# A change to a kernel

A Trainium2 kernel in raw Bass. Each change is traced through the code before it is run; then its result is given, and at the end why.

## The inputs

From the reference program:

~~~python
kernel_name = 'mk_macaron_d2_jaxref_r8_5f0de3'
~~~

The reference program's inputs, by name, type and shape:

~~~text
L0_attn_tokens: float32 [4, 512, 128]
L0_attn_norm_w: float32 [128]
L0_attn_Wq: float32 [128, 1024]
L0_attn_Wkv: float32 [128, 2048]
L0_attn_Wout: float32 [1024, 128]
L0_attn_Wg: float32 [128, 16]
L0_ffn_W1: float32 [512, 128]
L0_ffn_b1: float32 [512]
L0_ffn_W2: float32 [128, 512]
L0_ffn_b2: float32 [128]
L1_attn_ln_gamma: float32 [128]
L1_attn_ln_beta: float32 [128]
L1_attn_w_qkv: float32 [3072, 128]
L1_attn_w_out: float32 [128, 1024]
L1_attn_b_out: float32 [128]
L1_ffn_Wg: float32 [128, 8]
L1_ffn_bg: float32 [8]
L1_ffn_W1: float32 [8, 128, 512]
L1_ffn_W2: float32 [8, 512, 128]
L1_ffn_W3: float32 [8, 128, 512]
~~~

## The kernel

This version passes the check below. Parts that the changes do not touch are left out, as marked.

~~~python
import math
from contextlib import ExitStack
import concourse.bass as bass
from concourse import mybir
from concourse.bass import ds
F32 = mybir.dt.float32
F16 = mybir.dt.float16
BF16 = mybir.dt.bfloat16
I32 = mybir.dt.int32
U32 = mybir.dt.uint32
ALU = mybir.AluOpType
ACT = mybir.ActivationFunctionType
AX = mybir.AxisListType
PHASES = ("ffn", "attn0", "ffn", "moe", "attn1", "moe")
def macaron_block(nc: bass.Bass, ins, out, phases):
    tokens = ins["L0_attn_tokens"]
    NB, SEQ, D = tokens.shape
    P = 128
    TOK = NB * SEQ
    NT = TOK // P
    TPB = SEQ // P
    CH = 512
    NCH = TOK // CH
    TPC = CH // P
    INNER = ins["L0_attn_Wq"].shape[1]
    HEADS = ins["L0_attn_Wg"].shape[1]
# ... lines 27 to 29 left out
    DFF = ins["L0_ffn_W1"].shape[0]
    FB = DFF // P
    EXPERTS, _, H = ins["L1_ffn_W1"].shape
    HB = H // P
    TOPK = 2
    ETILES = (TOPK * TOK + EXPERTS * (P - 1)) // P
    W_UP = 64.0
    LN_EPS = 1e-5
    RMS_EPS = 2.0 ** -23
    Q_UP = W_UP * DH ** -0.5
# ... lines 40 to 43 left out
    with ctx:
        def sb(name, shape, dt):
            return ctx.enter_context(nc.sbuf_tensor(name, shape, dt))
        def sem(name):
            return ctx.enter_context(nc.semaphore(name))
        X = sb("X", [P, NT, D], F32)
        XN = sb("XN", [P, NT, D], F32)
        XTh = sb("XTh", [P, TOK], F16)
        XTl = sb("XTl", [P, TOK], F16)
        T32 = sb("T32", [P, CH], F32)
# ... lines 54 to 59 left out
        onesh = sb("onesh", [P, P], F16)
        sel = sb("sel", [P, P], F16)
        before = sb("before", [P, P], F16)
        neghalf = sb("neghalf", [P, NT], F32)
        bst = sb("bst", [P, NT, 6], F32)
        mv = sb("mv", [P, NT, 2], F32)
# ... lines 66 to 72 stand in the diff
        gamma = sb("gamma", [P, 1], F32)
        beta = sb("beta", [P, 1], F32)
        bgate = sb("bgate", [P, EXPERTS], F32)
        F1 = sb("F1", [P, FB, P], F16)
        F2 = sb("F2", [P, FB, D], F16)
        fsm = sb("fsm", [P, 2, 4], F32)
# ... lines 79 to 86 left out
        WGh = sb("WGh", [P, HEADS], F16)
# ... lines 88 to 95 left out
        RGh = sb("RGh", [P, EXPERTS], F16)
        RGl = sb("RGl", [P, EXPERTS], F16)
        wg_in = sb("wg_in", [P, HEADS + EXPERTS], F32)
        logits = sb("logits", [P, NT, EXPERTS], F32)
# ... lines 100 to 106 stand in the diff
        token_1 = sb("token_1", [P, NT], F16)
        pad_row = sb("pad_row", [P, ETILES], F32)
# ... lines 109 to 115 left out
        def carve(shape, dt):
            size = math.prod(shape)
            words = size if dt in (F32, I32, U32) else size // 2
            at = used[0]
            used[0] += words
            assert used[0] <= ARENA, used[0]
            v = arena[:, at:at + words]
            if dt != F32:
                v = v.bitcast(dt)
            names = "abcdef"[:len(shape)]
            if len(shape) > 1:
                v = v.rearrange(f"p ({' '.join(names)}) -> p {' '.join(names)}",
# ... lines 128 to 140 stand in the diff
        QKh = carve([RING, 2, CH], F16)
        QKl = carve([RING, 2, CH], F16)
# ... lines 143 to 147 left out
        PL = carve([2, 2, PCOLS], F16)
# ... lines 149 to 180 left out
        cnt = carve([4, EXPERTS], F32)
        cum = carve([EXPERTS, EXPERTS], F32)
        tile_e8 = carve([ETILES, EXPERTS], F32)
# ... lines 184 to 191 left out
        YS = carve([YRING, D], F32)
        ps = ctx.enter_context(nc.psum_tensor("ps", [P, 8, CH], F32))
        x_rows = nc.dram_tensor("x_rows", (TOK, D), F32).ap()
# ... lines 195 to 200 stand in the diff
        s_w1_in = sem("w1_in")
        s_out_done = sem("out_done")
        s_const_pool = sem("const_pool")
        s_dve_step = sem("dve_step")
        s_pool_step = sem("pool_step")
        s_f_abs = sem("f_abs")
        s_f_sum = sem("f_sum")
        s_f_tern = sem("f_tern")
        s_f_tp = sem("f_tp")
        s_f_got = sem("f_got")
        s_wa_hi = sem("wa_hi")
# ... lines 212 to 219 left out
        s_ln_mv = sem("ln_mv")
        s_ln_rstd = sem("ln_rstd")
        s_ln_xn = sem("ln_xn")
        s_ln_tp = sem("ln_tp")
# ... lines 224 to 232 stand in the diff
        s_x_ffn = sem("x_ffn")
# ... lines 234 to 293 left out
            def step(ins):
                n[0] += 1
                ins.then_inc(chain, 1)
                eng.wait_ge(chain, n[0])
# ... lines 298 to 321 left out
        NORM_ORDER = ((0, 0), (0, 1), (0, 2), (0, 3), (1, 0), (1, 1), (1, 2), (1, 3), (2, 0), (3, 0), (2, 1), (3, 1),
                      (2, 2), (3, 2), (2, 3), (3, 3), (4, 0), (4, 1), (4, 2), (4, 3), (5, 0), (5, 1), (5, 2), (5, 3))
        NORM_NO = {nc_: i + 1 for i, nc_ in enumerate(NORM_ORDER)}
# ... lines 325 to 330 stand in the diff
        FILL = ({0: ("down", 0, 3), 2: ("turn", 1, 1), 3: ("turn", 1, 2), 4: ("turn", 1, 3), 5: ("gate", 0, 1),
                 6: ("gate", 0, 2), 7: ("gate", 0, 3), 13: ("turn", 2, 0), 18: ("down", 1, 0), 20: ("turn", 3, 0),
                 21: ("turn", 2, 1), 26: ("down", 1, 1), 27: ("route", 0, 0), 28: ("turn", 3, 1), 29: ("turn", 2, 2),
# ... lines 334 to 339 left out
        def fill(a, t):
            return FILL[a].get(t, (None, None, None))
        def fill_read(a, t):
            kind, n, c = fill(a, t)
# ... lines 344 to 350 stand in the diff
                return s_g_exp, c + 1
            return s_r_lg, NCH * n + c + 1
        def tp_bank(n, c):
            return TP_BANK.get((n, c), 1)
        def up_bank(f, c, k):
            if f == 0:
                return (6, 7, 0, 1)[k]
            return 4 + k if c == NCH - 1 else 1
# ... lines 359 to 362 left out
        def route_bank(m, c):
            return 0 if c == NCH - 1 or (m, c) == (0, 2) else 1
        def quarters(t):
            return (2 * t - 4, 2 * t - 3) if 2 <= t < 14 else ()
# ... lines 367 to 374 stand in the diff
        TURNS = ITEMS + LAGS[-1]
# ... lines 376 to 384 left out
        UNIT_AT = (0, CH, 2 * CH)
        UNIT_W = (CH, CH, 2 * P)
# ... lines 387 to 394 left out
        def second_weights(i):
            bank = ps[:, 1 + i % 4, :]
            if i < 6:
                h_, l_, up = ((WQh, WQl, Q_UP), (WKh, WKl, W_UP), (WVh, WVl, W_UP))[i // 2]
                c = CH * (i % 2)
                return h_[:, c:c + CH], l_[:, c:c + CH], bank, up
            c = 4 * (i - 6)
            return WOh[:, c:c + 4], WOl[:, c:c + 4], bank.rearrange("p (c n) -> p c n", c=4), W_UP
# ... lines 403 to 413 stand in the diff
            sp.dma_start(wg_in[:, HEADS:HEADS + EXPERTS], ins["L1_ffn_Wg"]).then_inc(s_wa_in[4], 16)
            for i, (src, hi, lo) in enumerate(experts):
                if i == 0:
                    sp.wait_ge(s_wa_lo, 2)
                elif i == 1:
                    sp.wait_ge(s_lo_pool, 2)
                else:
                    sp.wait_ge(s_lo_dve, 2 * (i - 1))
                    sp.wait_ge(s_lo_pool, 2 + 2 * (i - 1))
                if len(src.shape) == 4:
                    dst = stage[:, i % 2, :].rearrange("p (e c d) -> p e c d", e=4, c=HB)
                else:
                    dst = stage[:, i % 2, :].rearrange("p (e h) -> p e h", e=4)
# ... lines 427 to 448 left out
            for c in range(NCH):
                sp.wait_ge(s_x_moe, TOPK * (NCH + c + 1))
                sp.dma_start(x_out[:, TPC * c:TPC * (c + 1), :], X[:, TPC * c:TPC * (c + 1), :]).then_inc(s_out_done, 16)
            sp.wait_ge(s_out_done, 16 * NCH)
        @block.gpsimd
        def _(pool):
# ... lines 455 to 457 left out
            step(g.affine_select(out=ident[:], in_=ones32[:], pattern=[[-1, P]], compare_op=ALU.is_equal, fill=0.0,
# ... lines 459 to 488 stand in the diff
                g.tensor_tensor(lo, src, hi, ALU.subtract).then_inc(s_lo_pool, 1)
            def quarter_low(q):
                src, hi, lo = quarter(q)
                pool.wait_ge(s_e_up, 2 + q // 2 + 1)
                g.tensor_tensor(lo, src, hi, ALU.subtract).then_inc(s_lo_pool, 1)
# ... lines 494 to 516 stand in the diff
                       allow_small_or_imprecise_dtypes=True)
                g.iota(pad_row[:], pattern=[[P, ETILES]], base=TOPK * TOK + 1, channel_multiplier=1,
                       allow_small_or_imprecise_dtypes=True)
                step(g.memset(upto[:], 1.0))
                step(g.tensor_copy(row_no[:], T32[:, 0:P]))
                step(g.tensor_copy(tile_no[:], T32[:, 0:ETILES]))
# ... lines 523 to 547 stand in the diff
                    if s is not None:
                        j = ITEMS * a + s
                        b = s & 1
                        for u in range(3):
                            cols = slice(UNIT_AT[u], UNIT_AT[u] + UNIT_W[u])
                            if u == 0:
                                pool.wait_ge(s_ph_act, j + 1)
                            else:
                                pool.wait_ge(s_ex_p, 3 * j + u + 1)
                                g.tensor_copy(PH[:, b, :, cols], P32[:, :, cols]).then_inc(s_ph_pool, 1)
                                pool.wait_ge(s_ph_pool, 2 * j + u)
                            g.tensor_tensor(PL[:, b, :, cols], P32[:, :, cols], PH[:, b, :, cols], ALU.subtract
# ... lines 560 to 565 stand in the diff
                                quarter_low(q)
# ... lines 567 to 575 left out
            def moe(m):
                pool.wait_ge(s_r_index, m + 1)
                pool.wait_ge(s_x_rows, 16 * NCH * (m + 1))
                def gather(t):
                    if t >= XRING:
                        pool.wait_ge(s_xs_lo, ETILES * m + t - XRING + 1)
# ... lines 582 to 584 left out
                def scatter(t):
                    pool.wait_ge(s_y_sb, ETILES * m + t + 1)
                    g.indirect_dma_start(y_rows, bass.IndirectOffsetOnAxis(ap=row_i[:, 1, t:t + 1], axis=0),
                                         YS[:, t % YRING, :], None).then_inc(s_y_out[t % YRING], 16)
                for u in range(ETILES + OUT_LAG):
                    if u < ETILES:
                        gather(u)
                    if u >= OUT_LAG:
# ... lines 593 to 600 stand in the diff
            attention_set()
            base_add(4, 0, bout[:])
            attention(1)
            moe(1)
# ... lines 605 to 619 stand in the diff
                    ins_ = a_.activation(XN[:, t, :], X[:, t, :], ACT.Identity, scale=rstd[:, t:t + 1],
                                         bias=shift[:, t:t + 1])
                ins_.then_inc(s_ln_xn, 1)
            def turned_x(n, c):
                act.wait_ge(s_ln_tp, NORM_NO[n, c])
                o = XTh[:, c * CH:(c + 1) * CH]
                bank = ps[:, tp_bank(n, c), :]
                if n == 1:
                    ins_ = a_.activation(o, bank, ACT.Copy, scale=normw[:])
                elif n == 4:
                    ins_ = a_.activation(o, bank, ACT.Identity, scale=gamma[:], bias=beta[:])
# ... lines 631 to 650 stand in the diff
                              ps[:, gate_bank(c), 0:TPC * HEADS], ACT.Exp, scale=-1.0 / W_UP).then_inc(s_g_exp, 1)
            def head_high(i):
                _, src, hi, _, up = heads[i]
                act.wait_ge(s_wa_in[i], 16)
                ins_ = a_.activation(hi, src, ACT.Copy, scale=up)
                if i < 2:
                    ins_.then_inc(s_wa_hi, 1)
                else:
                    a_.activation(src, src, ACT.Copy, scale=up).then_inc(s_e_up, 1)
            def quarter_high(q):
                src, hi, _ = quarter(q)
                act.wait_ge(s_e_in[q // 4 % 2], 16 * (q // 8 + 1))
                ins_ = a_.activation(hi, src, ACT.Copy, scale=W_UP)
                if q % 2 == 0:
                    ins_.then_inc(s_e_hi, 1)
# ... lines 666 to 694 stand in the diff
                act.wait_ge(s_att_set, a + 1)
                def body(t):
# ... lines 697 to 726 left out
                    def v_high():
# ... lines 728 to 731 left out
                        a_.activation(VH[:, p % RING, :, :, 0:DH],
                                      ps[:, 0, :].rearrange("p (a b c) -> p a b c", a=TPB, b=2), ACT.Copy,
                                      scale=1.0 / W_UP).then_inc(s_v_hi, 1)
# ... lines 735 to 741 left out
                    kind, n, c = fill(a, t)[:3]
# ... lines 743 to 751 left out
                        p_high()
# ... lines 753 to 759 stand in the diff
                        exps(2)
                    if m is not None:
# ... lines 762 to 769 stand in the diff
                        head_high(3)
# ... lines 771 to 774 left out
            def moe(m):
                act.wait_ge(s_r_exp, 2 * m + 1)
                a_.activation(wts[:, 1, :], wts[:, 0, :], ACT.Exp).then_inc(s_r_exp, 1)
# ... lines 778 to 790 left out
                def gate(t, w):
                    act.wait_ge(s_ab_ps, w + 1)
                    if t >= 2:
                        act.wait_ge(s_g32_rdy, w - 1)
# ... lines 795 to 816 stand in the diff
        def _(dve):
            v_ = nc.vector
            step = stepper(dve, s_dve_step)
            def stats(n, c):
                if n == 0:
                    dve.wait_ge(s_x_in[c], 16)
                elif n in (1, 3):
                    dve.wait_ge(s_x_ffn, NCH * (n // 2) + c + 1)
                elif n == 4:
                    dve.wait_ge(s_x_moe, TOPK * (c + 1))
                else:
                    dve.wait_ge(s_x_att, ITEMS * (n == 5) + PAIRS * (c + 1))
                for t in range(TPC * c, TPC * (c + 1)):
                    ins_ = v_.bn_stats(bst[:, t, :], X[:, t, :])
                step(ins_)
                for t in range(TPC * c, TPC * (c + 1)):
                    ins_ = v_.bn_aggr(mv[:, t, :], bst[:, t, :])
                ins_.then_inc(s_ln_mv, 1)
            def turned_x(n, c):
                dve.wait_ge(s_ln_hi, NORM_NO[n, c])
                h = XTh[:, c * CH:(c + 1) * CH]
                l = XTl[:, c * CH:(c + 1) * CH]
                src = ps[:, tp_bank(n, c), :]
                if n == 1:
                    ins_ = v_.scalar_tensor_tensor(l, src, normw[:], h, ALU.mult, ALU.subtract)
                elif n == 4:
                    step(v_.tensor_scalar(T32[:], src, gamma[:], beta[:], ALU.mult, ALU.add))
                    ins_ = v_.tensor_tensor(l, T32[:], h, ALU.subtract)
                else:
# ... lines 846 to 859 stand in the diff
                xs = X[:, TPC * c:TPC * (c + 1), :]
                v_.scalar_tensor_tensor(xs, ps[:, dn_bank(f, c), :].rearrange("p (t d) -> p t d", t=TPC), 0.5, xs,
                                        ALU.mult, ALU.add).then_inc(s_x_ffn, 1)
            def head_low(i):
                _, src, hi, lo, up = heads[i]
                dve.wait_ge(s_wa_hi, i + 1)
                v_.scalar_tensor_tensor(lo, src, up, hi, ALU.mult, ALU.subtract).then_inc(s_wa_lo, 1)
            def quarter_low(q):
                src, hi, lo = quarter(q)
                dve.wait_ge(s_e_hi, q // 2 + 1)
                v_.scalar_tensor_tensor(lo, src, W_UP, hi, ALU.mult, ALU.subtract).then_inc(s_lo_dve, 1)
            def gate_one(c):
                dve.wait_ge(s_g_exp, c + 1)
                gs = gates[:, TPC * c:TPC * (c + 1), :]
                v_.tensor_scalar(gs, gs, 1.0, None, ALU.add).then_inc(s_g_one, 1)
            def route(m, c):
                dve.wait_ge(s_r_ps, NCH * m + c + 1)
                lg = logits[:, TPC * c:TPC * (c + 1), :]
                src = ps[:, route_bank(m, c), TPC * EXPERTS * c:TPC * EXPERTS * (c + 1)]
                v_.tensor_scalar(lg, src.rearrange("p (t e) -> p t e", t=TPC), 1.0 / W_UP, None, ALU.mult
                                 ).then_inc(s_r_lg, 1)
                dve.wait_ge(s_r_lg, NCH * m + c + 1)
                step(v_.tensor_tensor(lg, lg, bgate[:].unsqueeze(1).broadcast_to([P, TPC, EXPERTS]), ALU.add))
                for t in range(TPC * c, TPC * (c + 1)):
                    ins_ = v_.max(top8[:, t, :], logits[:, t, :])
                step(ins_)
# ... lines 886 to 926 stand in the diff
                                    ).then_inc(s_wa_lo, 1)
            gate_one(0)
            def x_moe(m, c):
                xs = X[:, TPC * c:TPC * (c + 1), :]
                dve.wait_ge(s_y_got[c], 16 * TOPK * (m + 1))
                for j in range(TOPK):
                    if j == 0:
                        dve.wait_ge(s_x_half, NCH * m + c + 1)
                    else:
                        dve.wait_ge(s_x_moe, TOPK * (NCH * m + c) + j)
                    v_.tensor_tensor(xs, xs, Yt[:, c, j], ALU.add).then_inc(s_x_moe, 1)
            def attention(a):
# ... lines 939 to 941 left out
                def body(t):
# ... lines 943 to 999 left out
                    def add_out():
# ... lines 1001 to 1003 left out
                        if a == 1 and o % PAIRS == 0:
                            dve.wait_ge(s_x_based, 2 * NCH + seq_of(o) + 1)
                        q = seq_of(o) * TPB
                        xs = X[:, q:q + TPB, :]
# ... lines 1008 to 1016 stand in the diff
                        q_low()
# ... lines 1018 to 1022 left out
                    if m is not None:
# ... lines 1024 to 1029 stand in the diff
                        gate_one(c)
                    if kind == "route":
# ... lines 1032 to 1047 left out
            def moe(n, m):
# ... lines 1049 to 1091 left out
                for k in range(2):
                    v_.tensor_tensor(in_tile[:, :, 1 + k, :], in_tile[:, :, 3, :], w_r[:, k].unsqueeze(2).broadcast_to(every),
                                     ALU.mult)
                for j in (1, 0):
                    blk = slice(j * NT, (j + 1) * NT)
# ... lines 1097 to 1103 stand in the diff
                                      ALU.min, ALU.mult))
                v_.tensor_copy(tile_ei[:, 0:ETILES], tile_e[:, 1, 0:ETILES]).then_inc(s_r_tile, 1)
# ... lines 1106 to 1119 left out
                def product(t, w):
# ... lines 1121 to 1134 left out
                    if t in (8, 12, 16, 20):
                        c = t // 4 - 2
                        dve.wait_ge(s_ln_xn, NORM_NO[n, c])
# ... lines 1138 to 1140 left out
                def result(t, w):
# ... lines 1142 to 1144 left out
                        dve.wait_ge(s_y_out[k], moved(m, k, t))
                    v_.tensor_scalar(YS[:, k, :], ps[:, 5 + t % 2, 0:D], 0.5 / W_UP, None, ALU.mult).then_inc(s_y_sb, 1)
# ... lines 1147 to 1158 stand in the diff
            for i in range(8):
                dve.wait_ge(s_w_hi, i + 1)
                hi, lo, src, up = second_weights(i)
# ... lines 1162 to 1169 stand in the diff
            for c in range(NCH):
                x_moe(1, c)
        @block.tensor
        def _(pe):
            mm = nc.tensor.matmul
            def turned_x(n, c):
                pe.wait_ge(s_ln_xn, NORM_NO[n, c])
                for i in range(TPC):
                    ins_ = nc.tensor.transpose(ps[:, tp_bank(n, c), i * P:(i + 1) * P], XN[:, TPC * c + i, :], ident[:])
                ins_.then_inc(s_ln_tp, 1)
# ... lines 1180 to 1185 left out
                return ins_
            def up(f, c, k):
# ... lines 1188 to 1195 stand in the diff
                if f == 0 and c >= 2:
                    pe.wait_ge(s_x_ffn, c - 1)
                hi, lo = halves(f, c)
                for i in range(TPC):
                    for k in range(FB):
                        for part in (hi, lo):
                            ins_ = mm(ps[:, dn_bank(f, c), i * D:(i + 1) * D], part[:, k, i * P:(i + 1) * P],
                                      F2[:, k, :], start=(k == 0 and part is hi), stop=(k == FB - 1 and part is lo))
                ins_.then_inc(s_dn_ps, 1)
            def gate(c):
                pe.wait_ge(s_ln_lo, NORM_NO[1, c])
# ... lines 1207 to 1210 left out
            def route(m, c):
                pe.wait_ge(s_ln_lo, NORM_NO[3 + 2 * m, c])
                for t in range(TPC * c, TPC * (c + 1)):
                    tok = slice(t * P, (t + 1) * P)
                    split_mm(ps[:, route_bank(m, c), t * EXPERTS:(t + 1) * EXPERTS], XTh[:, tok], XTl[:, tok], RGh[:],
                             RGl[:], s_r_ps if t == TPC * c + TPC - 1 else None)
            pe.wait_ge(s_const_pool, 1)
            pe.wait_ge(s_f_abs, 2)
# ... lines 1219 to 1243 stand in the diff
                base = a * ITEMS
                pe.wait_ge(s_att_set, a + 1)
                def body(t):
                    p, m, s, v, o = items(t)
# ... lines 1248 to 1254 stand in the diff
                            pe.wait_ge(s_ln_lo, NORM_NO[NORM_IN_ATTENTION[a], seq_of(p)])
# ... lines 1256 to 1278 left out
                    def filled():
                        kind, n, c = fill(a, t)
# ... lines 1281 to 1454 left out
                def up(t, w):
                    k, e = t % 2, offsets[t]
                    pe.wait_ge(s_t_sb, w + 1)
                    if t >= 2:
                        pe.wait_ge(s_g32_rdy, w - 1)
                    for bank, wh, wl in ((1 + k, E1h, E1l), (3 + k, E3h, E3l)):
                        for f in range(HB):
                            whf = wh[:].rearrange("p e h -> p (e h)")[:, ds(e + f * P, P)]
                            wlf = wl[:].rearrange("p e h -> p (e h)")[:, ds(e + f * P, P)]
                            ins_ = split_mm(ps[:, bank, f * P:(f + 1) * P], whf, wlf, XTt[:, k, 0, :], XTt[:, k, 1, :])
                    ins_.then_inc(s_ab_ps, 1)
                    if t % 8 == 5 and t + 3 < ETILES:
                        load_offsets(t + 3)
                def down(t, w):
                    k, g, e = t % 2, t % GRING, offsets[t]
                    pe.wait_ge(s_g_lo, w + 1)
                    if t >= 2:
                        pe.wait_ge(s_y_sb, w - 1)
                    dst = ps[:, 5 + k, 0:D]
                    for f in range(HB):
                        wh = E2h[:].rearrange("p e c d -> p (e c d)")[:, ds(e + f * D, D)]
                        wl = E2l[:].rearrange("p e c d -> p (e c d)")[:, ds(e + f * D, D)]
                        mm(dst, GH[:, g, f, :], wh, start=(f == 0), stop=False)
                        mm(dst, GH[:, g, f, :], wl, start=False, stop=False)
                        ins_ = mm(dst, GL[:, g, f, :], wh, start=False, stop=(f == HB - 1))
                    ins_.then_inc(s_y_ps, 1)
# ... lines 1481 to 1526 left out
~~~

## The check

Each version is built for the chip and then run in the instruction-level simulator with its race detector on. The run must end, and the outputs must be finite and agree with the reference within bounds. A version can fail by a data race, a semaphore race, a deadlock, NaN or inf, wrong values, a read of memory that it has not written, or a refusal by the build. The simulator fills memory that was never written with NaN and refuses most reads of bytes that still belong to an earlier tile. The race detector takes semaphore waits and drains, with what follows from them, as order. Queue order serves between TensorE's matmuls and transposes, except in the row-tile case below; on another engine it does not order a compute instruction's write after an earlier compute instruction's read, whatever the distance. It also counts as data races, when nothing orders them, two engines on one PSUM bank and 32-partition quadrant, reads included; two matmuls from different row tiles of one tiling mode into one bank and quadrant; and two Pool instructions in which different Q7 cores both read or both write the same 16 partitions, the cores being counted from each operand's start partition. A wait on an engine's compute instruction covers its earlier compute instructions. Most reads of SBUF or PSUM bytes last written under another tensor's name are refused, padding included.

## Change 1, to the kernel above

~~~diff
--- before.py
+++ after.py
@@ -66,7 +66,8 @@
         rstd = sb("rstd", [P, NT], F32)
         shift = sb("shift", [P, NT], F32)
         pw = sb("pw", [P, 2, NT], F32)
-        b1c = sb("b1c", [P, FB], F32)
+        b1t = sb("b1t", [P, FB, P], F16)
+        unit = sb("unit", [P, P], F16)
         b2h = sb("b2h", [P, D], F32)
         bout = sb("bout", [P, D], F32)
         normw = sb("normw", [P, 1], F32)
@@ -100,7 +101,6 @@
         top8 = sb("top8", [P, NT, 8], F32)
         idx8 = sb("idx8", [P, NT, 8], U32)
         iota_e = sb("iota_e", [P, NT, EXPERTS], F32)
-        iota_t = sb("iota_t", [P, ETILES, EXPERTS], F32)
         upto = sb("upto", [P, EXPERTS, EXPERTS], F32)
         row_no = sb("row_no", [P, P], F16)
         tile_no = sb("tile_no", [P, ETILES], F16)
@@ -128,13 +128,11 @@
                                 **{c: s for c, s in zip(names, shape)})
             return v
         used[0] = 9248
-        h32_0 = carve([4, CH], F32)
         HH_0 = carve([2, FB, CH], F16)
         HL_0 = carve([2, FB, CH], F16)
         f_in = carve([2, FB, P], F32)
         f_low = carve([2, FB, P], F32)
         used[0] = 0
-        h32_1 = carve([2, CH], F32)
         HH_1 = carve([FB, CH], F16)
         HL_1 = carve([FB, CH], F16)
         RING = 4
@@ -195,6 +193,8 @@
         y_rows = nc.dram_tensor("y_rows", (TOPK * TOK + ETILES * P, D), F32).ap()
         s_x_in = [sem("x_in0"), sem("x_in1"), sem("x_in2"), sem("x_in3")]
         s_small_in = sem("small_in")
+        s_b1_in = sem("b1_in")
+        s_b1_set = sem("b1_set")
         s_f_in = sem("f_in")
         s_wa_in = [sem("wa_in0"), sem("wa_in1"), sem("wa_in2"), sem("wa_in3"), sem("wa_in4")]
         s_e_in = [sem("e_in0"), sem("e_in1")]
@@ -224,9 +224,7 @@
         s_ln_hi = sem("ln_hi")
         s_ln_lo = sem("ln_lo")
         s_up_ps = sem("up_ps")
-        s_h_relu = sem("h_relu")
-        s_h_hi_act = sem("h_hi_act")
-        s_h_hi_pool = sem("h_hi_pool")
+        s_h_hi = sem("h_hi")
         s_h_lo = sem("h_lo")
         s_dn_ps = sem("dn_ps")
         s_x_based = sem("x_based")
@@ -325,6 +323,7 @@
         TP_BANK = {(0, 0): 2, (0, 1): 3, (0, 2): 2, (0, 3): 3, (1, 0): 2, (3, 2): 2, (2, 3): 3, (3, 3): 2, (4, 0): 2,
                    (5, 3): 2}
         NORM_IN_ATTENTION = (1, 4)
+        NORM_ON_DVE = ((2, 3), (3, 3), (4, 0), (5, 3))
         STATS = ({0: (1, 1), 1: (1, 2), 2: (1, 3), 11: (2, 0), 18: (3, 0), 19: (2, 1), 26: (3, 1), 27: (2, 2), 34: (3, 2),
                   35: (2, 3)},
                  {0: (4, 1), 1: (4, 2), 2: (4, 3), 11: (5, 0), 19: (5, 1), 27: (5, 2), 35: (5, 3)})
@@ -344,7 +343,7 @@
             if kind == "turn":
                 return s_ln_lo, NORM_NO[n, c]
             if kind == "up":
-                return s_h_relu, NCH * FB + FB * n + c + 1
+                return s_h_lo, NCH * FB + FB * n + c + 1
             if kind == "down":
                 return s_x_ffn, NCH * n + c + 1
             if kind == "gate":
@@ -367,8 +366,8 @@
         def hidden(f, c, k):
             u = NCH * FB * f + FB * c + k
             if f == 0:
-                return u, h32_0[:, k, :], HH_0[:, c % 2, k, :], HL_0[:, c % 2, k, :]
-            return u, h32_1[:, k % 2, :], HH_1[:, k, :], HL_1[:, k, :]
+                return u, HH_0[:, c % 2, k, :], HL_0[:, c % 2, k, :]
+            return u, HH_1[:, k, :], HL_1[:, k, :]
         def halves(f, c):
             return (HH_0[:, c % 2], HL_0[:, c % 2]) if f == 0 else (HH_1, HL_1)
         LAGS = (0, 1, 2, 3, 4)
@@ -403,11 +402,19 @@
         block = ctx.enter_context(nc.Block())
         @block.sync
         def _(sp):
+            small = ((normw[:], ins["L0_attn_norm_w"].rearrange("(p a) -> p a", a=1)),
+                     (gamma[:], ins["L1_attn_ln_gamma"].rearrange("(p a) -> p a", a=1)),
+                     (beta[:], ins["L1_attn_ln_beta"].rearrange("(p a) -> p a", a=1)),
+                     (b2h[:], ins["L0_ffn_b2"].partition_broadcast(P)),
+                     (bout[:], ins["L1_attn_b_out"].partition_broadcast(P)),
+                     (bgate[:], ins["L1_ffn_bg"].partition_broadcast(P)))
             sp.dma_start(f_in[:, 0], ins["L0_ffn_W1"].rearrange("(c p) d -> p c d", p=P)).then_inc(s_f_in, 16)
             sp.dma_start(f_in[:, 1], ins["L0_ffn_W2"].rearrange("p (c f) -> p c f", c=FB)).then_inc(s_f_in, 16)
             x_in = tokens.rearrange("b (t p) d -> p (b t) d", p=P)
-            for c in range(NCH):
+            for c in range(1, NCH):
                 sp.dma_start(X[:, TPC * c:TPC * (c + 1), :], x_in[:, TPC * c:TPC * (c + 1), :]).then_inc(s_x_in[c], 16)
+            for dst, src in small:
+                sp.dma_start(dst, src, allow_slow_non_contiguous=True).then_inc(s_small_in, 16)
             for i, (src, dst, _, _, _) in enumerate(heads):
                 sp.dma_start(dst, src).then_inc(s_wa_in[i], 16)
             sp.dma_start(wg_in[:, 0:HEADS], ins["L0_attn_Wg"]).then_inc(s_wa_in[4], 16)
@@ -459,30 +466,39 @@
                                  base=0, channel_multiplier=1))
             g.memset(neghalf[:], -0.5)
             g.tensor_copy(identh[:], ident[:]).then_inc(s_const_pool, 1)
+            g.memset(unit[:], 0.0)
+            step(g.memset(b1t[:], 0.0))
+            g.memset(unit[0:1], 1.0 / W_UP)
+            g.memset(unit[32:33], 1.0 / W_UP)
+            b1r = b1t[:].rearrange("p a b -> p (a b)")
+            pool.wait_ge(s_b1_in, 32)
+            g.tensor_scalar(b1r[0:1], T32[0:1], W_UP, None, ALU.mult)
+            g.tensor_scalar(b1r[32:33], T32[32:33], W_UP, None, ALU.mult)
+            step(g.tensor_scalar(T32[32:33], T32[32:33], W_UP, None, ALU.mult))
+            g.tensor_tensor(b1r[32:33], T32[32:33], b1r[32:33], ALU.subtract).then_inc(s_b1_set, 1)
+            pool.wait_ge(s_b1_set, 1)
             def rstd_of(n, c):
                 pool.wait_ge(s_ln_mv, NORM_NO[n, c])
                 t4 = slice(TPC * c, TPC * (c + 1))
                 mean, var = mv[:, t4, 0], mv[:, t4, 1]
                 twice = {1: RMS_EPS, 4: LN_EPS}.get(n)
-                g.tensor_scalar(pw[:, 1, t4], mean, -1.0, None, ALU.mult)
+                on_act = (n, c) not in NORM_ON_DVE
+                if on_act:
+                    g.tensor_scalar(pw[:, 1, t4], mean, -1.0, None, ALU.mult)
                 if twice is None:
                     step(g.tensor_scalar(pw[:, 0, t4], var, LN_EPS, None, ALU.add))
                 else:
                     step(g.tensor_scalar(pw[:, 0, t4], var, 1.0 + twice, LN_EPS * twice, ALU.mult, ALU.add))
-                step(g.tensor_tensor(rstd[:, t4], pw[:, 0, t4], neghalf[:, t4], ALU.pow))
-                g.tensor_tensor(shift[:, t4], pw[:, 1, t4], rstd[:, t4], ALU.mult).then_inc(s_ln_rstd, 1)
+                root = g.tensor_tensor(rstd[:, t4], pw[:, 0, t4], neghalf[:, t4], ALU.pow)
+                if on_act:
+                    step(root)
+                    g.tensor_tensor(shift[:, t4], pw[:, 1, t4], rstd[:, t4], ALU.mult).then_inc(s_ln_rstd, 1)
+                else:
+                    root.then_inc(s_ln_rstd, 1)
             def base_add(n, c, row):
                 pool.wait_ge(s_ln_xn, NORM_NO[n, c])
                 xs = X[:, TPC * c:TPC * (c + 1), :]
                 g.tensor_tensor(xs, xs, row.unsqueeze(1).broadcast_to([P, TPC, D]), ALU.add).then_inc(s_x_based, 1)
-            def hidden_high(f, c, k):
-                u, h, hi, _ = hidden(f, c, k)
-                pool.wait_ge(s_h_relu, u + 1)
-                if f == 0 and c >= 2:
-                    pool.wait_ge(s_dn_ps, c - 1)
-                if f == 1:
-                    pool.wait_ge(s_dn_ps, NCH + c)
-                g.tensor_copy(hi, h).then_inc(s_h_hi_pool, 1)
             def head_low(i):
                 _, src, hi, lo, _ = heads[i]
                 pool.wait_ge(s_e_up, i - 1)
@@ -494,23 +510,22 @@
             def attention_set():
                 g.memset(MX, 0.0)
                 g.memset(VH, 1.0).then_inc(s_att_set, 1)
-            def constants():
-                step(g.memset(onesh[:], 1.0))
+            def attention_masks():
                 step(g.memset(sel[:], 0.0))
                 step(g.memset(sel[0:1], 1.0))
                 step(g.memset(sel[DH:DH + 1], 1.0))
                 step(g.memset(mask_qk[:], 0.0))
                 step(g.memset(mask_kq[:], 0.0))
-                g.affine_select(out=before[:], in_=onesh[:], pattern=[[1, P]], compare_op=ALU.is_gt, fill=0.0,
-                                base=0, channel_multiplier=-1)
                 g.affine_select(out=mask_qk[:, CH - P:CH], in_=mask_qk[:, CH - P:CH], pattern=[[-1, P]],
                                 compare_op=ALU.is_ge, fill=NEG, base=0, channel_multiplier=1)
                 step(g.affine_select(out=mask_kq[:], in_=mask_kq[:], pattern=[[1, P]], compare_op=ALU.is_ge, fill=NEG,
                                      base=0, channel_multiplier=-1))
                 step(g.tensor_copy(identb[:], ident[:]))
+            def routing_tables():
+                step(g.memset(onesh[:], 1.0))
+                g.affine_select(out=before[:], in_=onesh[:], pattern=[[1, P]], compare_op=ALU.is_gt, fill=0.0,
+                                base=0, channel_multiplier=-1)
                 g.iota(iota_e[:], pattern=[[0, NT], [1, EXPERTS]], base=0, channel_multiplier=0,
-                       allow_small_or_imprecise_dtypes=True)
-                g.iota(iota_t[:], pattern=[[1, ETILES], [0, EXPERTS]], base=0, channel_multiplier=0,
                        allow_small_or_imprecise_dtypes=True)
                 g.iota(T32[:, 0:P], pattern=[[1, P]], base=0, channel_multiplier=0, allow_small_or_imprecise_dtypes=True)
                 g.iota(T32[:, P:P + NT], pattern=[[P, NT]], base=1, channel_multiplier=1,
@@ -523,25 +538,20 @@
                 step(g.tensor_copy(token_1[:], T32[:, P:P + NT]))
                 step(g.affine_select(out=upto[:], in_=upto[:], pattern=[[1, EXPERTS], [-1, EXPERTS]],
                                      compare_op=ALU.is_ge, fill=0.0, base=0, channel_multiplier=0))
-                pool.wait_ge(s_small_in, 16 * 7)
-                step(g.tensor_scalar(b2h[:], b2h[:], 0.5, None, ALU.mult))
-                attention_set()
-            for c in range(NCH):
-                rstd_of(0, c)
-                if c == 1:
-                    constants()
+            rstd_of(0, 0)
+            rstd_of(0, 1)
+            pool.wait_ge(s_small_in, 16 * 6)
+            step(g.tensor_scalar(b2h[:], b2h[:], 0.5, None, ALU.mult))
             base_add(0, 0, b2h[:])
+            rstd_of(0, 2)
+            attention_set()
             base_add(0, 1, b2h[:])
-            for c in range(NCH):
-                for k in range(FB):
-                    hidden_high(0, c, k)
-                if c == 0:
-                    base_add(0, 2, b2h[:])
-                if c == 1:
-                    base_add(0, 3, b2h[:])
-                    rstd_of(1, 0)
-                if c == 2:
-                    head_low(2)
+            rstd_of(0, 3)
+            rstd_of(1, 0)
+            base_add(0, 2, b2h[:])
+            attention_masks()
+            base_add(0, 3, b2h[:])
+            head_low(2)
             def attention(a):
                 def body(t):
                     p, m, s, v, o = items(t)
@@ -560,6 +570,7 @@
                                             ).then_inc(s_pl, 1)
                     if a == 0 and t == 0:
                         head_low(3)
+                        routing_tables()
                     if a == 0:
                         for q in quarters(t):
                             if q % 2 == 1:
@@ -593,8 +604,6 @@
                         scatter(u - OUT_LAG)
             attention(0)
             base_add(2, 3, b2h[:])
-            for k in range(FB):
-                hidden_high(1, 3, k)
             rstd_of(3, 3)
             moe(0)
             rstd_of(4, 0)
@@ -605,15 +614,9 @@
         @block.scalar
         def _(act):
             a_ = nc.scalar
-            cols = ((b1c[:], ins["L0_ffn_b1"].rearrange("(c p) -> p c", p=P)),
-                    (normw[:], ins["L0_attn_norm_w"].rearrange("(p a) -> p a", a=1)),
-                    (gamma[:], ins["L1_attn_ln_gamma"].rearrange("(p a) -> p a", a=1)),
-                    (beta[:], ins["L1_attn_ln_beta"].rearrange("(p a) -> p a", a=1)),
-                    (b2h[:], ins["L0_ffn_b2"].partition_broadcast(P)),
-                    (bout[:], ins["L1_attn_b_out"].partition_broadcast(P)),
-                    (bgate[:], ins["L1_ffn_bg"].partition_broadcast(P)))
-            for dst, src in cols:
-                a_.dma_start(dst, src, allow_slow_non_contiguous=True).then_inc(s_small_in, 16)
+            a_.dma_start(X[:, 0:TPC, :], tokens.rearrange("b (t p) d -> p (b t) d", p=P)[:, 0:TPC, :]).then_inc(s_x_in[0], 16)
+            for r in (0, 32):
+                a_.dma_start(T32[r:r + 1], ins["L0_ffn_b1"].rearrange("(a n) -> a n", a=1)).then_inc(s_b1_in, 16)
             def normed(n, c):
                 act.wait_ge(s_ln_rstd, NORM_NO[n, c])
                 for t in range(TPC * c, TPC * (c + 1)):
@@ -631,20 +634,18 @@
                 else:
                     ins_ = a_.activation(o, bank, ACT.Copy)
                 ins_.then_inc(s_ln_hi, 1)
-            def relu(f, c, k):
-                u, h, _, _ = hidden(f, c, k)
+            def hidden_high(f, c, k):
+                u, hi, _ = hidden(f, c, k)
                 act.wait_ge(s_up_ps, u + 1)
-                if f == 0 and u >= 4:
-                    act.wait_ge(s_h_lo, u - 3)
-                if f == 1 and FB * c + k >= 2:
-                    act.wait_ge(s_h_lo, u - 1)
-                a_.activation(h, ps[:, up_bank(f, c, k), :], ACT.Relu, bias=b1c[:, k:k + 1]).then_inc(s_h_relu, 1)
-            def hidden_high(f, c, k):
-                u, h, hi, _ = hidden(f, c, k)
-                act.wait_ge(s_h_relu, u + 1)
-                if c >= 1:
+                if f == 0 and c >= 2:
+                    act.wait_ge(s_dn_ps, c - 1)
+                if f == 1 and c >= 1:
                     act.wait_ge(s_dn_ps, NCH + c)
-                a_.activation(hi, h, ACT.Copy).then_inc(s_h_hi_act, 1)
+                a_.activation(hi, ps[:, up_bank(f, c, k), :], ACT.Relu).then_inc(s_h_hi, 1)
+            def ternary(k):
+                act.wait_ge(s_f_tp, k + 1)
+                a_.activation((F1, F2)[k][:].rearrange("p a b -> p (a b)"), ps[:, 1 + 3 * k, :], ACT.Copy
+                              ).then_inc(s_f_got, 1)
             def gate_exp(c):
                 act.wait_ge(s_g_ps, c + 1)
                 a_.activation(gates[:, TPC * c:TPC * (c + 1), :].rearrange("p a b -> p (a b)"),
@@ -666,29 +667,32 @@
                 else:
                     a_.activation(src, src, ACT.Copy, scale=W_UP).then_inc(s_e_up, 1)
             normed(0, 0)
+            turned_x(0, 0)
+            ternary(0)
             normed(0, 1)
-            turned_x(0, 0)
+            for k in range(FB):
+                hidden_high(0, 0, k)
+            ternary(1)
+            turned_x(0, 1)
             normed(0, 2)
-            turned_x(0, 1)
+            for k in range(FB):
+                hidden_high(0, 1, k)
+            turned_x(0, 2)
+            normed(0, 3)
             head_high(0)
-            act.wait_ge(s_small_in, 16 * 7)
-            for c in range(NCH):
-                if c == 3:
-                    normed(1, 0)
-                    turned_x(1, 0)
-                for k in range(FB):
-                    relu(0, c, k)
-                if c == 0:
-                    normed(0, 3)
-                    turned_x(0, 2)
-                    head_high(1)
-                if c == 1:
-                    turned_x(0, 3)
-                    head_high(2)
-                if c == 2:
-                    act.wait_ge(s_wa_in[4], 32)
-                    a_.activation(WGh[:], wg_in[:, 0:HEADS], ACT.Copy, scale=W_UP).then_inc(s_wa_hi, 1)
-                    a_.activation(RGh[:], wg_in[:, HEADS:HEADS + EXPERTS], ACT.Copy, scale=W_UP).then_inc(s_wa_hi, 1)
+            turned_x(0, 3)
+            for k in range(FB):
+                hidden_high(0, 2, k)
+            act.wait_ge(s_small_in, 16 * 6)
+            normed(1, 0)
+            head_high(1)
+            turned_x(1, 0)
+            for k in range(FB):
+                hidden_high(0, 3, k)
+            act.wait_ge(s_wa_in[4], 32)
+            a_.activation(WGh[:], wg_in[:, 0:HEADS], ACT.Copy, scale=W_UP).then_inc(s_wa_hi, 1)
+            a_.activation(RGh[:], wg_in[:, HEADS:HEADS + EXPERTS], ACT.Copy, scale=W_UP).then_inc(s_wa_hi, 1)
+            head_high(2)
             gate_exp(0)
             def attention(a):
                 base = a * ITEMS
@@ -753,7 +757,7 @@
                     if kind == "turn":
                         turned_x(n, c)
                     if kind == "up":
-                        relu(1, n, c)
+                        hidden_high(1, n, c)
                     if kind == "gate":
                         gate_exp(c)
                     if s is not None:
@@ -762,8 +766,6 @@
                         minus_max()
                     if p is not None:
                         v_high()
-                    if kind == "up":
-                        hidden_high(1, n, c)
                     if t - 1 in STATS[a]:
                         normed(*STATS[a][t - 1])
                     if a == 0 and t == 0:
@@ -795,22 +797,18 @@
                     a_.activation(SA[:, t % 2, :], ps[:, 1 + t % 2, :], ACT.Silu, scale=1.0 / W_UP).then_inc(s_a_sb, 1)
                 run_tiles(m, (x_high, transposed, gate, None))
             attention(0)
-            normed(2, 3)
             turned_x(3, 2)
             turned_x(2, 3)
             for k in range(FB):
-                relu(1, 3, k)
-            normed(3, 3)
+                hidden_high(1, 3, k)
             turned_x(3, 3)
             moe(0)
             for i in range(8):
                 act.wait_ge(s_w_tp, i + 1)
                 hi, lo, src, up = second_weights(i)
                 a_.activation(hi, src, ACT.Copy, scale=up).then_inc(s_w_hi, 1)
-            normed(4, 0)
             turned_x(4, 0)
             attention(1)
-            normed(5, 3)
             turned_x(5, 3)
             moe(1)
         @block.vector
@@ -846,14 +844,16 @@
                     ins_ = v_.tensor_tensor(l, src, h, ALU.subtract)
                 ins_.then_inc(s_ln_lo, 1)
             def hidden_low(f, c, k):
-                u, h, hi, lo = hidden(f, c, k)
-                if f == 0:
-                    dve.wait_ge(s_h_hi_pool, u + 1)
-                elif c < NCH - 1:
-                    dve.wait_ge(s_h_hi_act, FB * c + k + 1)
-                else:
-                    dve.wait_ge(s_h_hi_pool, NCH * FB + k + 1)
-                v_.tensor_tensor(lo, h, hi, ALU.subtract).then_inc(s_h_lo, 1)
+                u, hi, lo = hidden(f, c, k)
+                dve.wait_ge(s_h_hi, u + 1)
+                v_.scalar_tensor_tensor(lo, ps[:, up_bank(f, c, k), :], 0.0, hi, ALU.max, ALU.subtract
+                                        ).then_inc(s_h_lo, 1)
+            def normed(n, c):
+                dve.wait_ge(s_ln_rstd, NORM_NO[n, c])
+                for t in range(TPC * c, TPC * (c + 1)):
+                    ins_ = v_.tensor_scalar(XN[:, t, :], X[:, t, :], mv[:, t, 0:1], rstd[:, t:t + 1], ALU.subtract,
+                                            ALU.mult)
+                ins_.then_inc(s_ln_xn, 1)
             def x_ffn(f, c):
                 dve.wait_ge(s_dn_ps, NCH * f + c + 1)
                 dve.wait_ge(s_x_based, NCH * f + c + 1)
@@ -886,41 +886,45 @@
                 for t in range(TPC * c, TPC * (c + 1)):
                     ins_ = v_.max_index(idx8[:, t, :], top8[:, t, :], logits[:, t, :])
                 step(ins_)
+            def ternary(k):
+                step(v_.tensor_scalar(f_low[:, k], f_in[:, k], fsm[:, k, 3:4], None, ALU.is_lt))
+                v_.scalar_tensor_tensor(f_in[:, k], f_in[:, k], fsm[:, k, 2:3], f_low[:, k], ALU.is_gt, ALU.subtract
+                                        ).then_inc(s_f_tern, 1)
+            stats(0, 0)
             dve.wait_ge(s_f_in, 32)
             for k in range(2):
                 v_.tensor_reduce(fsm[:, k, 0:1], f_in[:, k], AX.XY, ALU.add, apply_absolute_value=True
                                  ).then_inc(s_f_abs, 1)
-            stats(0, 0)
+            stats(0, 1)
             dve.wait_ge(s_f_sum, 1)
-            for k in range(2):
-                step(v_.tensor_scalar(fsm[:, k, 1:2], ps[:, 0, k:k + 1], 1.0 / (DFF * D), 1e-5, ALU.mult, ALU.add))
-                v_.tensor_scalar(fsm[:, k, 2:3], fsm[:, k, 1:2], 0.5, None, ALU.mult)
-                step(v_.tensor_scalar(fsm[:, k, 3:4], fsm[:, k, 1:2], -0.5, None, ALU.mult))
-                step(v_.tensor_scalar(f_low[:, k], f_in[:, k], fsm[:, k, 3:4], None, ALU.is_lt))
-                v_.scalar_tensor_tensor(f_in[:, k], f_in[:, k], fsm[:, k, 2:3], f_low[:, k], ALU.is_gt, ALU.subtract
-                                        ).then_inc(s_f_tern, 1)
-            for c in range(1, NCH):
-                stats(0, c)
-            for k, dst in enumerate((F1, F2)):
-                dve.wait_ge(s_f_tp, k + 1)
-                v_.tensor_copy(dst[:].rearrange("p a b -> p (a b)"), ps[:, 1 + 3 * k, :]).then_inc(s_f_got, 1)
+            step(v_.tensor_scalar(fsm[:, :, 1], ps[:, 0, 0:2], 1.0 / (DFF * D), 1e-5, ALU.mult, ALU.add))
+            v_.tensor_scalar(fsm[:, :, 2], fsm[:, :, 1], 0.5, None, ALU.mult)
+            step(v_.tensor_scalar(fsm[:, :, 3], fsm[:, :, 1], -0.5, None, ALU.mult))
+            ternary(0)
             turned_x(0, 0)
+            ternary(1)
+            for k in range(FB):
+                hidden_low(0, 0, k)
             turned_x(0, 1)
+            stats(0, 2)
+            for k in range(FB):
+                hidden_low(0, 1, k)
+                if k == 1:
+                    stats(0, 3)
+            x_ffn(0, 0)
+            stats(1, 0)
+            turned_x(0, 2)
             head_low(0)
-            for c in range(NCH):
-                for k in range(FB):
-                    hidden_low(0, c, k)
-                    if k == 1 and c >= 1:
-                        x_ffn(0, c - 1)
-                        if c == 1:
-                            stats(1, 0)
-                        if c == 3:
-                            turned_x(1, 0)
-                if c == 0:
-                    turned_x(0, 2)
-                if c == 1:
+            for k in range(FB):
+                hidden_low(0, 2, k)
+                if k == 1:
                     turned_x(0, 3)
-                    head_low(1)
+            x_ffn(0, 1)
+            head_low(1)
+            turned_x(1, 0)
+            for k in range(FB):
+                hidden_low(0, 3, k)
+            x_ffn(0, 2)
             dve.wait_ge(s_wa_hi, 4)
             v_.scalar_tensor_tensor(WGl[:], wg_in[:, 0:HEADS], W_UP, WGh[:], ALU.mult, ALU.subtract).then_inc(s_wa_lo, 1)
             v_.scalar_tensor_tensor(RGl[:], wg_in[:, HEADS:HEADS + EXPERTS], W_UP, RGh[:], ALU.mult, ALU.subtract
@@ -1008,9 +1012,6 @@
                         v_.scalar_tensor_tensor(xs, ps[:, 1, :].rearrange("p (t d) -> p t d", t=TPB), 1.0 / W_UP, xs,
                                                 ALU.mult, ALU.add).then_inc(s_x_att, 1)
                     kind, n, c = fill(a, t)[:3]
-                    before_ = fill(a, t - 1)
-                    if before_[0] == "up":
-                        hidden_low(1, before_[1], before_[2])
                     if m is not None:
                         maxima(0)
                     if p is not None:
@@ -1024,6 +1025,8 @@
                         maxima(2)
                     if kind == "turn":
                         turned_x(n, c)
+                    if kind == "up":
+                        hidden_low(1, n, c)
                     if kind == "down":
                         x_ffn(n, c)
                     if kind == "gate":
@@ -1097,7 +1100,8 @@
                     v_.tensor_tensor(in_row[:, blk, :], row_no[:].unsqueeze(1).broadcast_to([P, NT, P]),
                                      at_r[:, 1, blk].unsqueeze(2).broadcast_to([P, NT, P]), ALU.is_equal
                                      ).then_inc(s_r_row, 1)
-                step(v_.tensor_tensor(tile_e8, iota_t[:], cnt[:, 2, :].unsqueeze(1).broadcast_to([P, ETILES, EXPERTS]),
+                step(v_.tensor_tensor(tile_e8, tile_no[:].unsqueeze(2).broadcast_to([P, ETILES, EXPERTS]),
+                                      cnt[:, 2, :].unsqueeze(1).broadcast_to([P, ETILES, EXPERTS]),
                                       ALU.is_ge))
                 step(v_.tensor_reduce(tile_e[:, 0, 0:ETILES], tile_e8, AX.X, ALU.add))
                 step(v_.tensor_scalar(tile_e[:, 1, 0:ETILES], tile_e[:, 0, 0:ETILES], float(EXPERTS - 1), float(H),
@@ -1147,12 +1151,14 @@
                 run_tiles(m, (x_low, None, product, result))
             attention(0)
             turned_x(3, 2)
+            normed(2, 3)
             turned_x(2, 3)
             route(0, 2)
             for k in range(FB):
                 hidden_low(1, 3, k)
             x_ffn(1, 3)
             stats(3, 3)
+            normed(3, 3)
             turned_x(3, 3)
             route(0, 3)
             moe(3, 0)
@@ -1162,8 +1168,10 @@
                 v_.scalar_tensor_tensor(lo, src, up, hi, ALU.mult, ALU.subtract).then_inc(s_w_lo, 1)
             x_moe(0, 0)
             stats(4, 0)
+            normed(4, 0)
             turned_x(4, 0)
             attention(1)
+            normed(5, 3)
             turned_x(5, 3)
             route(1, 3)
             moe(5, 1)
@@ -1188,8 +1196,10 @@
                 u, bank = NCH * FB * f + FB * c + k, up_bank(f, c, k)
                 pe.wait_ge(s_ln_lo, NORM_NO[2 * f, c])
                 if f == 0 and u >= 4:
-                    pe.wait_ge(s_h_relu, u - 3)
-                mm(ps[:, bank, :], F1[:, k, :], XTh[:, c * CH:(c + 1) * CH], start=True, stop=False)
+                    pe.wait_ge(s_h_lo, u - 3)
+                mm(ps[:, bank, :].rearrange("p (a b) -> p a b", a=TPC), b1t[:, k, :],
+                   unit[:].unsqueeze(1).broadcast_to([P, TPC, P]), start=True, stop=False)
+                mm(ps[:, bank, :], F1[:, k, :], XTh[:, c * CH:(c + 1) * CH], start=False, stop=False)
                 mm(ps[:, bank, :], F1[:, k, :], XTl[:, c * CH:(c + 1) * CH], start=False, stop=True).then_inc(s_up_ps, 1)
             def down(f, c):
                 pe.wait_ge(s_h_lo, NCH * FB * f + FB * (c + 1))
@@ -1219,25 +1229,30 @@
             for k in range(2):
                 ins_ = mm(ps[:, 0, k:k + 1], ones32[:], fsm[:, k, 0:1], start=True, stop=True)
             ins_.then_inc(s_f_sum, 1)
-            for k in range(2):
+            def ternary(k):
                 pe.wait_ge(s_f_tern, k + 1)
                 for c in range(FB):
                     ins_ = nc.tensor.transpose(ps[:, 1 + 3 * k, c * P:(c + 1) * P], f_in[:, k, c, :], ident[:])
                 ins_.then_inc(s_f_tp, 1)
             turned_x(0, 0)
+            ternary(0)
             turned_x(0, 1)
-            pe.wait_ge(s_f_got, 2)
-            for c in range(NCH):
+            pe.wait_ge(s_b1_set, 1)
+            pe.wait_ge(s_f_got, 1)
+            for k in range(FB):
+                up(0, 0, k)
+            ternary(1)
+            for c in range(1, NCH):
+                pe.wait_ge(s_ln_lo, NORM_NO[0, c - 1])
+                if c < NCH - 1:
+                    turned_x(0, c + 1)
+                else:
+                    turned_x(1, 0)
                 for k in range(FB):
                     up(0, c, k)
-                if c < 2:
-                    pe.wait_ge(s_ln_lo, NORM_NO[0, c])
-                    turned_x(0, c + 2)
-                if c >= 1:
-                    down(0, c - 1)
-                if c == 2:
-                    pe.wait_ge(s_ln_lo, NORM_NO[0, 2])
-                    turned_x(1, 0)
+                if c == 1:
+                    pe.wait_ge(s_f_got, 2)
+                down(0, c - 1)
             pe.wait_ge(s_wa_lo, 4)
             gate(0)
             def attention(a):
@@ -1248,7 +1263,7 @@
                     def project_q():
                         j = base + p
                         if p == 0 and a == 0:
-                            pe.wait_ge(s_h_relu, NCH * FB)
+                            pe.wait_ge(s_h_lo, NCH * FB)
                         if p == 0 and a == 1:
                             pe.wait_ge(s_w_lo, 8)
                         if p % PAIRS == 0:
~~~

### Trace

1. Hunks in order.
- `b1c` becomes `b1t`/`unit`. `iota_t`, `h32_0` and `h32_1` go. `s_b1_in`, `s_b1_set` and `s_h_hi` arrive.
- `NORM_ON_DVE` names four norms. `fill_read` for "up" uses `s_h_lo`. `hidden` loses its fp32 copy.
- Sync takes six small loads and X chunks 1-3. ACT loads X chunk 0 and b1 into `T32` rows 0 and 32.
- Pool builds `b1t`/`unit`, splits `constants` in two, drops `hidden_high` and reorders its start.
- ACT writes the high half straight from PSUM. It also copies F1/F2.
- DVE takes the low half from PSUM, plus four norms. `tile_e8` reads `tile_no`.
- PE adds a bias matmul and is reordered.

2. Space. Added: 4*128*2 + 128*2 = 1280 bytes per partition. If EXPERTS is 8 and TOK 2048, ETILES is 39, so `iota_t` frees 1248 and `b1c` 16. Growth is negligible.

3. Arena. `HH_0` and `HL_0` now take words 9248-13344, `f_in` and `f_low` 13344-15392, inside the former 9248-17440. `HH_1` and `HL_1` take 0-2048, so the ring starts at 2048 instead of 3072. Later attention buffers move down 1024 words and may overlap `HH_0`. Its last reader is `down(0,3)`, the fill of turn 0. ACT's exponentials follow PE products queued after it, and the Trainium skill's tensor engine page says matmuls complete in program order. The exact carves of lines 143-147 and 149-180 are left out.

4. Bias values. Row 0 of `b1r` holds fp16(64b). Row 32 holds 64b minus its own fp16 rounding. `unit` is 1/64 in rows 0 and 32 and zero elsewhere, and `b1t` is zero elsewhere. K=128 thus gives b. Stationary is [128,128], moving [128,4,128] with a zero step, output one full 512-column bank. `start=True` covers all of it, then two matmuls accumulate. Column k*128+p matches the old `(c p)` layout.

5. Pool cores. An operand starting at partition 32 is served by core 0, whereas the full memset used core 2 there. `step(g.memset(b1t[:], 0.0))` waits, covering the `unit` memset too. From there to `pool.wait_ge(s_b1_set, 1)` each partition-32 operand is on core 0. Later full-width Pool work comes after that wait. That question is answered by the two waits.

6. Is the rewrite of `T32[32:33]` safe? `g.tensor_scalar(b1r[32:33], T32[32:33], ...)` reads the row, and `step(g.tensor_scalar(T32[32:33], T32[32:33], ...))` writes it with no wait between. Read literally, the check does not let Pool's queue order this write after the earlier read. The values are right in order: same core, same partition, and the writer reads the row itself. The unchanged `head_high` has the same shape on ACT: `a_.activation(hi, src, ...)` followed at i=2 by `a_.activation(src, src, ...)`, no wait between, in a version that passes. That suggests the detector accepts a write whose own instruction reads the same bytes, but it does not prove it for Pool. The place stays open as the main risk.

7. Rest of the load. `s_b1_in` receives 2*16 and Pool waits for the full 32. `T32` is rewritten by `routing_tables` after `s_b1_set`. PE waits `s_b1_set` 1 before its first `up`, which covers `unit` as well.

8. Are constants still ordered now that `attention_set()` precedes `attention_masks()`? PE's `s_att_set` wait no longer covers masks, `sel` and `identb`. Pool's `head_low(2)` comes after the masks and increments `s_lo_pool`. It makes the low weights of head 2, apparently WV. V is projected at turn 0 (`v_high` under p), before masked items at turn 1. PE's wait for those weights is in left-out lines, but the weights need it in any case. `routing_tables` runs at turn 0, before Pool's later `s_pl` increments, on which the attention products feeding `moe` depend.

9. Small inputs. Six DMAs give 96. Pool waits 96 before `b2h`, ACT before `normed(1,0)`. DVE reads `normw` after `s_ln_hi` 5, hence after ACT's wait.

10. Start-up, chunk 0. DVE does stats, `s_f_abs` 2, stats, then `s_f_sum`, `ternary(0)`. PE: `turned_x(0,0)`, `ternary(0)`, `turned_x(0,1)`. ACT: `normed(0,0)`, `turned_x(0,0)`, `ternary(0)`, `normed(0,1)`. No cycle. `up(0,0,3)` writes bank 1 after `s_f_got` 1. `up(0,0,2)` writes bank 0 after DVE read the sums, through `s_f_tern` 1.

11. Middle. At c=1 PE needs xn 3; ACT gives it after `turned_x(0,1)`, from `stats(0,2)` and Pool's third rstd. u=4 waits `s_h_lo` 1, so unit 0 has been read by ACT and DVE. `down(0,0)` waits `s_f_got` 2 and `s_h_lo` 4. DVE's `x_ffn(0,0)` needs `s_x_based` 1, available. At c=2 `hidden_high` waits `s_dn_ps` 1, reached. `turned_x(0,3)` needs xn 4, and Pool's `rstd_of(0,3)` needs only mv 4.

12. Last. At c=3 PE waits ln_lo 3, then xn 5. `stats(1,0)` follows `x_ffn(0,0)`, Pool gives rstd 5 and ACT runs `normed(1,0)`. u=15 waits `s_h_lo` 12. `hidden_high(0,3,k)` waits `s_dn_ps` 2, already issued. `x_ffn(0,2)` meets `s_x_based` 3. Bank 2 is reused after ln_lo 3, bank 3 after ln_lo 2.

13. New PSUM reads by DVE. `scalar_tensor_tensor(lo, ps..., 0.0, hi, ...)` has one PSUM input, legal, and waits `s_h_hi` u+1, so ACT is off the bank. `fill_read` now waits the DVE read of bank 1. `hidden_low` writes `HL` after ACT's `s_dn_ps` wait, transitively.

14. Norms on DVE. `s_ln_xn` 14 is ACT's. DVE's `turned_x(3,2)` waits ln_hi 14 before `normed(2,3)` makes 15. ACT's next, 18, follows `turned_x(4,0)`, hence 17. Value 24 follows `turned_x(5,2)`, assuming its fill turn. With 36 turns, `STATS` at 35 never triggers ACT's `normed`. Does `stats(3,3)` overwrite `mv` unordered after DVE's read? `turned_x(2,3)` waits ln_hi 15, which follows PE's transpose and so DVE's xn increment. Ordered.

15. `tile_e8` compares tile numbers 0..38 from `tile_no`, exact in fp16, against `cnt`. Same values as `iota_t`.

16. Weighing. Nothing is certain to fail. Riskiest is the in-place rewrite of `T32[32:33]`, which would be a data race if the queue rule is applied literally. Against that stands the twin in `head_high`. The riskiest new cross-engine access, DVE reading the up banks, is closed by `dve.wait_ge(s_h_hi, u + 1)` and, among the `up` calls of the first FFN, by `pe.wait_ge(s_h_lo, u - 3)`; in attention `fill_read` waits for it. The forecast is a pass, with that race as the alternative.

Verdict before the run: it passes the check (chance of passing: 69 in 100).

### Result

The version passed the check. It also gave the right result on a Trainium2 chip.

## Why change 1 passed

A near version failed with a data race:

~~~text
RaceCondition: Serialization hazard (Pool instruction with Q7 core 0 reading SBUF partitions 32-47 then Pool instruction with Q7 core 2 reading SBUF partitions 32-47): the earlier instruction is Pool instruction #17 and engine Pool is only synchronized with Pool instructions through #16 when the current instruction issues; two Q7 cores both reading, or both writing, the same 16 SBUF partitions at the same time can corrupt data and hang the Pool engine (seen on trn2 hardware). Make the Pool engine wait for the earlier instruction's completion before it issues the current one.
Earlier instruction:
[cut]
~~~

From that version to this one:

~~~diff
--- before.py
+++ after.py
@@ -477,4 +477,5 @@
             step(g.tensor_scalar(T32[32:33], T32[32:33], W_UP, None, ALU.mult))
             g.tensor_tensor(b1r[32:33], T32[32:33], b1r[32:33], ALU.subtract).then_inc(s_b1_set, 1)
+            pool.wait_ge(s_b1_set, 1)
             def rstd_of(n, c):
                 pool.wait_ge(s_ln_mv, NORM_NO[n, c])
~~~

The easiest place to break is the Pool start-up. `g.tensor_tensor(b1r[32:33], T32[32:33], b1r[32:33], ALU.subtract)` starts at partition 32, so core 0 reads partitions 32-47. The next Pool instruction, in `rstd_of(0, 0)`, reads `mv` at full width. There core 2 serves partitions 32-47.

The preceding `step(...)` waits only for the in-place `T32` rewrite, not for this subtract. `pool.wait_ge(s_b1_set, 1)` waits for the subtract's own increment, so core 2 starts after core 0 has finished.

The near version lacks exactly that line. Its message names core 0 then core 2, both reading partitions 32-47, the earlier being Pool #17 while Pool is synchronized only through #16. The added wait covers only one Pool instruction that the preceding `step(...)` did not, and that is the subtract, so #17 is the subtract. The message is cut before it shows the later instruction, which is likely the first one of `rstd_of(0, 0)`.

The deciding rule, on two cores and the same 16 partitions, comes from the check and the message. The GPSIMD page of the Trainium skill supports the need for a wait, since consecutive Pool instructions are no barrier between cores.

On the other side, `step(g.memset(b1t[:], 0.0))` separates the full-width memsets from the partition-32 operands. This version passed in the simulator and gave the right result on the chip. The near version's message is a simulator one, and no chip run of it is shown.

The trace in hindsight. The forecast was right. Step 5 decided it: it named the core change at partition 32 and both waits. Step 16 ranked the `T32[32:33]` rewrite as riskiest, yet the near version's run points to step 5's place.

False in step 11: "needs only mv 4". In Pool's queue `rstd_of(0, 3)` also stands behind `s_small_in` 96 and `s_ln_xn` 1 and 2. All are reachable, so no cycle follows.

The result settles step 6's doubt for this version: the unwaited read then in-place write of `T32[32:33]` raised no report. Why the checker accepts it is not shown.

Steps 3 and 8 rested on left-out carves and weight waits, with head 2 as WV a guess. Step 14 assumed 36 turns and the fill turn of `turned_x(5, 2)`.

To carry over. When Pool work on a few rows starting at partition 32 is added, check that a completion wait or an explicit drain stands before and after it wherever a neighbouring Pool instruction starts at partition 0 and both read, or both write, the same partitions. A wait on the instruction before the last one does not cover the last.
